# A change to a kernel

A Trainium2 kernel in raw Bass. Each change is traced through the code before it is run; then its result is given, and at the end why.

## The inputs

The reference program's inputs, by name, type and shape:

~~~text
x: float32 [512, 512]
src: int32 [16896]
dst: int32 [16896]
edge_type_2: int32 [16896]
L0_gnn_Wq: float32 [512, 512]
L0_gnn_bq: float32 [512]
L0_gnn_Wk: float32 [512, 512]
L0_gnn_bk: float32 [512]
L0_gnn_Wv: float32 [512, 512]
L0_gnn_bv: float32 [512]
L0_gnn_Wo: float32 [512, 512]
L0_gnn_bo: float32 [512]
L0_gnn_W1: float32 [512, 1024]
L0_gnn_b1: float32 [1024]
L0_gnn_W2: float32 [1024, 512]
L0_gnn_b2: float32 [512]
L0_gnn_g1: float32 [512]
L0_gnn_be1: float32 [512]
L0_gnn_g2: float32 [512]
L0_gnn_be2: float32 [512]
L1_gnn_lin_W: float32 [512, 512]
L1_gnn_lin_b: float32 [512]
L1_gnn_lin_a: float32 [512]
L1_gnn_conv_W1: float32 [2, 512, 512]
L1_gnn_conv_b1: float32 [2, 512]
L1_gnn_conv_a: float32 [2]
L1_gnn_conv_W2: float32 [2, 512, 512]
L1_gnn_conv_b2: float32 [2, 512]
L1_gnn_bn_gamma: float32 [2, 512]
L1_gnn_bn_beta: float32 [2, 512]
L2_gnn_W: float32 [512, 512]
L2_gnn_b: float32 [512]
L3_gnn_basis1: float32 [30, 512, 512]
L3_gnn_att1: float32 [2, 30]
L3_gnn_gate_w1: float32 [2, 512, 1]
L3_gnn_root1: float32 [512, 512]
L3_gnn_bias1: float32 [512]
L3_gnn_basis2: float32 [30, 512, 512]
L3_gnn_att2: float32 [2, 30]
L3_gnn_gate_w2: float32 [2, 512, 1]
L3_gnn_root2: float32 [512, 512]
L3_gnn_bias2: float32 [512]
~~~

## The kernel

This version passes the check below. Parts that the changes do not touch are left out, as marked.

~~~python
from contextlib import ExitStack
import concourse.bass as bass
import numpy as np
from concourse import mybir
F32 = mybir.dt.float32
F32R = mybir.dt.float32r
BF16 = mybir.dt.bfloat16
F16 = mybir.dt.float16
I32 = mybir.dt.int32
ALU = mybir.AluOpType
ACT = mybir.ActivationFunctionType
P = 128
N = 512
D = 512
C = D // P
HEADS = 8
HD = D // HEADS
EDGES = 16896
ECH = EDGES // P
LN_EPS = 1e-5
FIELDS = 2 * C
FBITS = 3
UNIT_BITS = FBITS * (FIELDS - 1)
TOO_MANY = 1.0e6
HOT = 16
FIRST_TILE, TILE_EVERY = 2, 10
TILE_LAG = 8
def act_hots(n):
    return n // 5 * 3 + (0, 0, 1, 1, 2)[n % 5]
def on_act(n):
    return act_hots(n + 1) > act_hots(n)
assert EDGES % P == 0 and FBITS * FIELDS <= 24
BASES = 30
RELS = 2
KB = C * BASES
Q = RELS * C
COLT = 4
UNITS = P // COLT
BATCH = 4
BATCHES = UNITS // BATCH
EARLY_UNITS = 8
WEIGHTS = ("q", "k", "v", "o", "f1a", "f1b", "f2a", "f2b", "lin",
           "c1_0", "c2_0", "c1_1", "c2_1", "gcn", "root1", "root2")
WSLOTS = 4
LAST_READ = {"q": ("q_psum", C), "k": ("k_psum", C), "v": ("v_psum", C), "o": ("o_psum", C),
# ... lines 46 to 48 left out
ROWS = ("bv", "bo", "g1", "be1", "b2", "g2", "be2", "lin_b", "lin_a", "gcn_b", "bias1", "bias2")
RSLOTS = 6
COLS = {}
# ... lines 52 to 54 left out
NCOLS = sum(n for _, n in COLS.values())
def build(nc, x, src, dst, etype, weights, rows, cols, alphas, att, basis, scratch, out):
    with ExitStack() as ctx:
        def sb(name, shape, dt=F32):
            return ctx.enter_context(nc.sbuf_tensor(name, shape, dt))
        names = {}
        def sem(name):
            if name not in names:
                names[name] = ctx.enter_context(nc.semaphore(name))
            return names[name]
        bank = [ctx.enter_context(nc.psum_tensor(f"bank{i}", [P, N], F32)) for i in range(8)]
        def places(first, then):
            with ExitStack() as early:
                a = [early.enter_context(nc.sbuf_tensor(*t)) for t in first]
            return a + [ctx.enter_context(nc.sbuf_tensor(*t)) for t in then]
        xr = sb("xr", [P, C, D])
        hr = sb("hr", [P, C, D])
# ... lines 72 to 76 left out
        vr, adjT, G0_hi, G0_lo = places(
            [("vr", [P, C, D], F32), ("adjT", [P, C, N], F32)],
            [("G0_hi", [P, C, D], F32R), ("G0_lo", [P, C, D], F32R)])
# ... lines 80 to 86 left out
        stage, G1_hi, G1_lo = places(
            [("stage", [P, 2, BATCH, D], F32)],
            [("G1_hi", [P, C, D], F32R), ("G1_lo", [P, C, D], F32R)])
# ... lines 90 to 96 left out
        x_hi, x_lo = gated1_hi, gated1_lo
# ... lines 98 to 118 left out
        def col(name, i=0, n=1):
            at = COLS[name][0]
            return colsb[:, at + i:at + i + n]
        def row(name):
            return rring[:, ROWS.index(name) % RSLOTS, :]
        def weight(name):
            slot = WEIGHTS.index(name) % WSLOTS
            return (wring01 if slot < 2 else wring23)[:, slot % 2, :, :]
        def need_row(eng, name):
            i = ROWS.index(name)
            eng.wait_ge(sem(f"row_slot{i % RSLOTS}_loaded"), 16 * (i // RSLOTS + 1))
        def need_weight(eng, name):
            i = WEIGHTS.index(name)
            eng.wait_ge(sem(f"weight_slot{i % WSLOTS}_loaded"), 16 * (i // WSLOTS + 1))
        def st(use, c, a, b=None):
            return stat[:, use, c, a:(a + 1 if b is None else b)]
        def norms(use, c):
            return 2 * C + 2 * c + use - 1 if use in (2, 3) else use * C + c + 1
        def blk(t, c):
            return slice(c * t, (c + 1) * t)
        with nc.Block() as block:
            @block.sync
            def _(sp):
                for i, e in enumerate((src, dst, etype)):
                    sp.dma_start(edge_i[:, i, :], e).then_inc(sem("edges_loaded"), 16)
                sp.dma_start(xr[:, :, :], x).then_inc(sem("x_loaded"), 16)
                sp.dma_start(colsb[:, :], cols).then_inc(sem("cols_loaded"), 16)
                sp.dma_start(alph[:, :], alphas.partition_broadcast(P)).then_inc(sem("cols_loaded"), 16)
                sp.wait_ge(sem("att_zero"), 1)
                for layer in range(2):
                    for c in range(C):
                        for r in range(RELS):
                            q = r * C + c
                            sp.dma_start(attw[c * BASES:(c + 1) * BASES, layer, q:q + 1],
                                         att[layer, r, :].rearrange("(b a) -> b a", a=1)).then_inc(
                                             sem("att_loaded"), 16)
                for n in range(2 * UNITS + BATCH):
                    if n < 2 * UNITS:
                        if n >= BATCH:
                            sp.wait_ge(sem("basis_used"), n - BATCH + 1)
                        sp.dma_start(bring[0:KB, n % BATCH, :, :], basis[n]).then_inc(
                            sem(f"basis{n % BATCH}_loaded"), 16)
                    if n % BATCH == BATCH - 1 and n >= 2 * BATCH - 1:
                        b = n // BATCH - 1
                        sp.wait_ge(sem("stage_ready"), (b + 1) * BATCH)
                        layer, g = divmod(b, BATCHES)
                        for j in range(COLT):
                            at = j * UNITS + g * BATCH
                            sp.dma_start(scratch[layer, at:at + BATCH, :, :].rearrange("g q o -> q g o"),
                                         stage[32 * j:32 * j + Q, b % 2, :, :]).then_inc(sem(f"w_stored{b % 2}"), 16)
                for c in range(C):
                    sp.wait_ge(sem("rel1_out_sum"), c + 1)
                    sp.dma_start(out[:, c, :], hr[:, c, :]).then_inc(sem("out_stored"), 16)
                sp.wait_ge(sem("out_stored"), 16 * C)
            @block.gpsimd
            def _(pool):
                pool.memset(attw[:, :, :], 0.0).then_inc(sem("att_zero"), 1)
                pool.iota(iota[:, :], [[1, N]], base=0, channel_multiplier=0,
                          allow_small_or_imprecise_dtypes=True).then_inc(sem("iota"), 1)
                pool.memset(zeros[:, :], 0.0).then_inc(sem("zeros"), 1)
                pool.memset(ones[:, :], 1.0).then_inc(sem("ones"), 1)
                pool.memset(ident[:, :], 0.0).then_inc(sem("ident0"), 1)
                pool.wait_ge(sem("ident0"), 1)
                pool.affine_select(out=ident[:, :], in_=ident[:, :], compare_op=ALU.not_equal, fill=1.0,
                                   base=0, pattern=[[-1, P]], channel_multiplier=1).then_inc(sem("ident"), 1)
                for i in range(WSLOTS):
                    pool.dma_start(weight(WEIGHTS[i]), weights[i]).then_inc(sem(f"weight_slot{i}_loaded"), 16)
                for i in range(RSLOTS):
                    pool.dma_start(row(ROWS[i]), rows[i, :].partition_broadcast(P)).then_inc(
                        sem(f"row_slot{i}_loaded"), 16)
                def load_weight(name):
                    i = WEIGHTS.index(name)
                    last, tiles = LAST_READ[WEIGHTS[i - WSLOTS]]
                    pool.wait_ge(sem(last), tiles)
                    pool.dma_start(weight(name), weights[i]).then_inc(sem(f"weight_slot{i % WSLOTS}_loaded"), 16)
                def load_row(name, last):
                    i = ROWS.index(name)
                    pool.wait_ge(sem(last), C)
                    pool.dma_start(row(name), rows[i, :].partition_broadcast(P)).then_inc(
                        sem(f"row_slot{i % RSLOTS}_loaded"), 16)
                def load_w(layer):
                    for par in range(2):
                        pool.wait_ge(sem(f"w_stored{par}"), (layer + 1) * (BATCHES // 2) * COLT * 16)
                    if layer:
                        pool.wait_ge(sem("w_lo"), RELS)
                    else:
                        pool.wait_ge(sem("agg2_psum"), C)
                    pool.dma_start(qkw[:, :, :], scratch[layer]).then_inc(sem("w_loaded"), 16)
                for n in ("f1a", "f1b", "f2a"):
                    load_weight(n)
                load_row("be2", "v")
                load_row("lin_b", "h_plus_bo")
                load_weight("f2b")
                load_row("lin_a", "h1")
                load_row("gcn_b", "h1")
                load_row("bias1", "h1_plus_b2")
                load_weight("lin")
                load_weight("c1_0")
                load_weight("c2_0")
                load_weight("c1_1")
                load_row("bias2", "x1")
                for n in ("c2_1", "gcn", "root1", "root2"):
                    load_weight(n)
                load_w(0)
                load_w(1)
            @block.scalar
            def _(act):
                def root(use, c):
                    act.wait_ge(sem("var_inverse"), norms(use, c))
                    act.activation(st(use, c, 9), st(use, c, 8), ACT.Sqrt).then_inc(sem("rstd"), 1)
                def relu_norm(use, c, done):
                    root(use, c)
                    act.wait_ge(sem(f"nbias{use}"), c + 1)
                    act.activation(hr[:, c, :], xr[:, c, :], ACT.Relu, scale=st(use, c, 9),
                                   bias=st(use, c, 10)).then_inc(sem(done), 1)
                def turn(done, dest, c):
                    act.wait_ge(sem(done + "_psum"), c + 1)
                    act.copy(dest[:, :, blk(P, c)],
                             bank[4 + c % 2][:, :].rearrange("p (f n) -> p f n", f=C)).then_inc(sem(done), 1)
                def take(done, dest, c, bias=0.0, func=ACT.Identity, b=None):
                    act.wait_ge(sem(done + "_psum"), c + 1)
                    act.activation(dest, bank[c % C][:, :], func, bias=bias).then_inc(sem(b or done), 1)
                unit = iter(range(2 * UNITS))
                def stage_units(n):
                    for u in (next(unit) for _ in range(n)):
                        b = u // BATCH
                        act.wait_ge(sem("basis_used"), u + 1)
                        if b >= 2 and u % BATCH == 0:
                            act.wait_ge(sem(f"w_stored{b % 2}"), (b // 2) * COLT * 16)
                        act.copy(stage[:, b % 2, u % BATCH, :], bank[6 + u % 2][:, :]).then_inc(
                            sem("stage_ready"), 1)
                def qk_take(t):
                    which, c = divmod(t, C)
                    if which == 0:
                        act.wait_ge(sem("bq8"), 1)
                        act.wait_ge(sem("q_psum"), c + 1)
                        act.activation(qT[:, c, :], bank[c][:, :], ACT.Identity, scale=HD ** -0.5,
                                       bias=bq8[:, c:c + 1]).then_inc(sem("q"), 1)
                    else:
                        take("k", kT[:, c, :], c, col("bk", c))
                def distances(i):
# ... lines 260 to 262 left out
                    act.activation(distance[:, i % 2, :], iota[:, 0:P], ACT.Abs, scale=-1.0,
                                   bias=dst_lo[:, n:n + 1]).then_inc(sem("distance"), 1)
                my_chunks = [n for n in range(ECH) if on_act(n)]
                for c in range(C):
                    root(0, c)
                for c in range(C):
                    act.wait_ge(sem("nbias0"), c + 1)
                    act.activation(hr[:, c, :], xr[:, c, :], ACT.Relu, scale=st(0, c, 9),
                                   bias=st(0, c, 10)).then_inc(sem("h0"), 1)
                act.wait_ge(sem("edge_step"), 8)
                act.wait_ge(sem("iota"), 1)
# ... lines 274 to 276 left out
                for n in range(ECH):
                    if on_act(n):
# ... lines 279 to 284 left out
                        act.activation(hot_d[:, n % HOT, :], distance[:, i % 2, :], ACT.Relu,
                                       scale=minus_w[:, n:n + 1], bias=weight_f[:, n:n + 1]).then_inc(
                                           sem("act_hot_ready"), 1)
                    t, at = divmod(n - FIRST_TILE - TILE_LAG, TILE_EVERY)
# ... lines 289 to 294 left out
                act.activation(cnt[:, 0, :, :], digits[:, 0:C, :], ACT.Copy,
                               accum_out=tally[:, 0:1]).then_inc(sem("counts0"), 1)
                stage_units(EARLY_UNITS - 4)
                for it in range(2 * C):
                    for half in range(2):
                        act.wait_ge(sem("centred"), 2 * it + half + 1)
                        sc = s01[:, (it % 2) * C + 2 * half:(it % 2) * C + 2 * half + 2, :]
                        act.activation(sc, sc, ACT.Exp).then_inc(sem("exped"), 1)
                    stage_units(BATCH)
                stage_units(4)
                act.wait_ge(sem("pv_used"), 2 * C)
                for c in range(C):
                    act.copy(s0[:, c, :], bank[c][:, :]).then_inc(sem("ao"), 1)
                root(1, 0)
                root(1, 1)
                turn("adjT", adjT, 0)
                turn("adjT", adjT, 1)
                root(1, 2)
                turn("adjT", adjT, 2)
                turn("adjT", adjT, 3)
                root(1, 3)
                for c in range(C):
                    turn("h1T", hT, c)
                for t in range(2 * C):
                    take("ff1", s01[:, t, :], t, col("b1", t), ACT.Relu)
                for c in range(C):
                    root(2, c)
                    relu_norm(3, c, "h2")
                    if c == 1:
                        turn("hT2", hT, 0)
                        turn("hT2", hT, 1)
                turn("hT2", hT, 2)
                turn("hT2", hT, 3)
                def batch_norm(l, c):
                    root(4 + l, c)
                    act.wait_ge(sem(f"bnb{l}"), c + 1)
                    act.activation(s1[:, c, :], s1[:, c, :], ACT.Relu, scale=st(4 + l, c, 10),
                                   bias=st(4 + l, c, 11)).then_inc(sem(f"bn{l}"), 1)
                def x3_hi(c):
                    act.wait_ge(sem("x3_psum"), c + 1)
                    act.copy(x_hi[:, :, blk(P, c)],
                             bank[4 + c % 2][:, :].rearrange("p (f n) -> p f n", f=C)).then_inc(sem("x3_hi"), 1)
                for c in range(C):
                    take("agg0", hT[:, c, :], c)
                for l in range(2):
                    for c in range(C):
                        take(f"c1_{l}", s0[:, c, :], c, col("c1b", l * C + c), b=f"c1_{l}_sum")
                    take(f"c2_{l}", s1[:, 0, :], 0, col("c2b", l * C))
                    take(f"c2_{l}", s1[:, 1, :], 1, col("c2b", l * C + 1))
                    batch_norm(l, 0)
                    take(f"c2_{l}", s1[:, 2, :], 2, col("c2b", l * C + 2))
                    take(f"c2_{l}", s1[:, 3, :], 3, col("c2b", l * C + 3))
                    batch_norm(l, 1)
                    if l == 0:
                        x3_hi(0)
                        batch_norm(0, 2)
                        x3_hi(1)
                        stage_units(2)
                        batch_norm(0, 3)
                        take("agg1", hT[:, 0, :], 0)
                        x3_hi(2)
                        take("agg1", hT[:, 1, :], 1)
                        x3_hi(3)
                        take("agg1", hT[:, 2, :], 2)
                        take("agg1", hT[:, 3, :], 3)
                        stage_units(2)
                    else:
                        stage_units(1)
                        batch_norm(1, 2)
                        stage_units(1)
                        batch_norm(1, 3)
                        stage_units(4)
                act.wait_ge(sem("deg"), 1)
                act.activation(gcn_s[:, :, 2], gcn_s[:, :, 1], ACT.Sqrt).then_inc(sem("dinv"), 1)
                root(6, 0)
                for c in range(C):
                    if c + 1 < C:
                        root(6, c + 1)
                    act.wait_ge(sem("gcn_nb"), c + 1)
                    act.activation(hr[:, c, :], xr[:, c, :], ACT.Relu, scale=gcn_s[:, c, 3:4],
                                   bias=gcn_s[:, c, 4:5]).then_inc(sem("h_gcn"), 1)
                    if c == 0:
                        stage_units(2)
                for c in range(C):
                    take("agg2", hT[:, c, :], c)
                stage_units(2)
                def gates(layer, c):
                    act.wait_ge(sem("gates_psum"), layer * C + c + 1)
                    act.activation(gate[:, layer, c, :], bank[4 + c % 2][:, 0:RELS], ACT.Sigmoid).then_inc(
                        sem("sigmoid"), 1)
                def gated(layer, c):
                    act.wait_ge(sem("sigmoid"), layer * C + c + 1)
                    for rel, g in enumerate((gated0_hi, gated1_hi)):
                        act.activation(g[:, c, :], hr[:, c, :], ACT.Copy,
                                       scale=gate[:, layer, c, rel:rel + 1]).then_inc(sem("gated_hi"), 1)
                def G_hi(layer, rel):
                    for c in range(C):
                        act.wait_ge(sem(f"G{rel}_psum"), layer * C + c + 1)
                        act.copy((G0_hi, G1_hi)[rel][:, c, :], bank[c][:, :]).then_inc(sem("G_hi"), 1)
                def split_w(layer, rel):
                    if layer:
                        act.wait_ge(sem("rel_psum"), C)
                    else:
                        act.wait_ge(sem("basis_used"), 2 * UNITS)
                    act.wait_ge(sem("w_loaded"), 16 * (layer + 1))
                    act.copy(w_hi[:, blk(C, rel), :], qkw[:, blk(C, rel), :]).then_inc(sem("w_hi"), 1)
                relu_norm(7, 0, "h_rel0")
                relu_norm(7, 1, "h_rel0")
                turn("relT0", hT, 0)
                turn("relT0", hT, 1)
                stage_units(2)
                relu_norm(7, 2, "h_rel0")
                stage_units(2)
                relu_norm(7, 3, "h_rel0")
                gates(0, 0)
                gates(0, 1)
                gated(0, 0)
                gated(0, 1)
                stage_units(2)
                turn("relT0", hT, 2)
                turn("relT0", hT, 3)
                gates(0, 2)
                gates(0, 3)
                gated(0, 2)
                gated(0, 3)
                split_w(0, 0)
                G_hi(0, 0)
                split_w(0, 1)
                act.wait_ge(sem("w_stored0"), (BATCHES // 2) * 2 * COLT * 16)
                act.wait_ge(sem("w_stored1"), (BATCHES // 2) * 2 * COLT * 16)
                G_hi(0, 1)
                for c in range(C):
                    if c == C - 1:
                        split_w(1, 0)
                        split_w(1, 1)
                    turn("relT1", hT, c)
                    gates(1, c)
                    gated(1, c)
                G_hi(1, 0)
                G_hi(1, 1)
            @block.vector
            def _(dve):
                steps = [0]
                def step(ins):
                    steps[0] += 1
                    ins.then_inc(sem("dve_step"), 1)
                    return steps[0]
                def after(n):
                    dve.wait_ge(sem("dve_step"), n)
# ... lines 444 to 469 left out
                def norm_stats(use, t, c, width=1):
                    dve.bn_stats(st(use, c, 0, 6), t).then_inc(sem("dve_step"), 1)
                    steps[0] += 1
                    after(steps[0])
                    after(step(dve.bn_aggr(st(use, c, 6, 8), st(use, c, 0, 6))))
                    after(step(dve.tensor_scalar(st(use, c, 7), st(use, c, 7), LN_EPS, None, ALU.add)))
                    dve.reciprocal(st(use, c, 8), st(use, c, 7)).then_inc(sem("var_inverse"), 1)
                def nbias(use, c):
                    dve.wait_ge(sem("rstd"), norms(use, c))
                    dve.tensor_scalar(st(use, c, 10), st(use, c, 6), st(use, c, 9), -1.0, ALU.mult,
                                      ALU.mult).then_inc(sem(f"nbias{use}"), 1)
                def take_v(c):
                    if c == 0:
                        need_row(dve, "bv")
                    dve.wait_ge(sem("v_psum"), c + 1)
                    dve.tensor_tensor(vr[:, c, :], bank[c][:, :], row("bv"), ALU.add).then_inc(sem("v"), 1)
# ... lines 486 to 544 left out
                NH = N // 2
                tmp = softmax_tmp
                def scores_of(it):
                    return s01[:, (it % 2) * C:(it % 2 + 1) * C, :].rearrange("p c (a n) -> p (c a) n", a=2)
# ... lines 549 to 564 left out
                for it in range(2 * C):
# ... lines 566 to 572 left out
                    for half in range(2):
                        heads = sc[:, 4 * half:4 * half + 4, :]
                        dve.tensor_tensor(heads, heads, tmp[:, 0:1, :].to_broadcast([P, 4, NH]),
                                          ALU.subtract).then_inc(sem("centred"), 1)
                    if it + 1 < 2 * C:
                        take_scores(it + 1, 0)
# ... lines 579 to 588 left out
                def affine_norm(use, t, c, g, be, dest, done):
                    dve.wait_ge(sem("var_inverse"), norms(use, c))
                    after(step(dve.scalar_tensor_tensor(t, t, st(use, c, 6), row(g), ALU.subtract, ALU.mult)))
                    dve.wait_ge(sem("rstd"), norms(use, c))
                    dve.scalar_tensor_tensor(dest, t, st(use, c, 9), be, ALU.mult, ALU.add).then_inc(sem(done), 1)
                for c in range(C):
                    dve.wait_ge(sem("hT0_psum"), c + 1)
                    dve.tensor_tensor(hr[:, c, :], hr[:, c, :], row("bo"), ALU.add).then_inc(sem("h_plus_bo"), 1)
                dve.wait_ge(sem("ident"), 1)
                for c in range(C):
# ... lines 599 to 618 left out
                for c in range(C):
                    dve.wait_ge(sem("h0"), c + 1)
                    dve.tensor_tensor(xr[:, c, :], xr[:, c, :], row("be2"), ALU.add).then_inc(sem("x_plus"), 1)
                dve.wait_ge(sem("adjT"), C)
                for c in range(C):
                    dve.tensor_copy(adjT_r[:, c, :], adjT[:, c, :]).then_inc(sem("adjT_r"), 1)
                def split(x, c, done):
                    after(step(dve.tensor_copy(x_hi[:, c, :], x[:, c, :])))
                    dve.tensor_tensor(x_lo[:, c, :], x[:, c, :], x_hi[:, c, :].bitcast(F32),
                                      ALU.subtract).then_inc(sem(done), 1)
                for c in range(C):
                    dve.wait_ge(sem("ff2_psum"), c + 1)
# ... lines 631 to 648 left out
                def batch_scale(l, c):
                    dve.wait_ge(sem("rstd"), norms(4 + l, c))
                    after(step(dve.tensor_scalar(st(4 + l, c, 10), st(4 + l, c, 9), col("gam", l * C + c), None,
                                                 ALU.mult)))
                    after(step(dve.tensor_scalar(st(4 + l, c, 11), st(4 + l, c, 6), st(4 + l, c, 10), -1.0,
                                                 ALU.mult, ALU.mult)))
                    dve.tensor_scalar(st(4 + l, c, 11), st(4 + l, c, 11), col("bet", l * C + c), None,
                                      ALU.add).then_inc(sem(f"bnb{l}"), 1)
                def x3_lo(c):
                    dve.wait_ge(sem("x3_hi"), c + 1)
                    dve.tensor_tensor(x_lo[:, :, blk(P, c)], bank[4 + c % 2][:, :].rearrange("p (f n) -> p f n", f=C),
                                      x_hi[:, :, blk(P, c)].bitcast(F32), ALU.subtract).then_inc(sem("x3"), 1)
                for l in range(2):
                    for c in range(C):
                        dve.wait_ge(sem(f"c1_{l}_sum"), c + 1)
                        after(step(dve.tensor_scalar(vr[:, c, :], s0[:, c, :], 0.0, alph[:, l:l + 1], ALU.min,
                                                     ALU.mult)))
                        dve.scalar_tensor_tensor(s0[:, c, :], s0[:, c, :], 0.0, vr[:, c, :], ALU.max,
                                                 ALU.add).then_inc(sem(f"c1_{l}"), 1)
                    for c in range(C + (2 if l == 0 else 1)):
                        if c < C:
                            dve.wait_ge(sem(f"c2_{l}"), c + 1)
                            norm_stats(4 + l, s1[:, c, :], c)
                        if 1 <= c <= C:
                            batch_scale(l, c - 1)
                        if l == 0 and c >= 2:
                            x3_lo(c - 2)
                for c in range(C + 2):
                    if c < C:
                        dve.wait_ge(sem("x4_psum"), c + 1)
                        dve.tensor_tensor(xr[:, c, :], xr[:, c, :], bank[4 + c % 2][:, :], ALU.add).then_inc(
                            sem("x5"), 1)
                        dve.wait_ge(sem("x5"), c + 1)
                        norm_stats(6, xr[:, c, :], c)
                    if 1 <= c <= C:
                        dve.wait_ge(sem("dinv"), 1)
                        dve.wait_ge(sem("rstd"), norms(6, c - 1))
                        scale, bias = gcn_s[:, c - 1, 3:4], gcn_s[:, c - 1, 4:5]
                        after(step(dve.tensor_scalar(scale, st(6, c - 1, 9), gcn_s[:, c - 1, 2:3], None, ALU.mult)))
                        dve.tensor_scalar(bias, st(6, c - 1, 6), scale, -1.0, ALU.mult, ALU.mult).then_inc(
                            sem("gcn_nb"), 1)
                    if c >= 2:
                        dve.wait_ge(sem("h_gcn"), c - 1)
                        split(hr, c - 2, "h_gcn_parts")
                need_row(dve, "gcn_b")
                for c in range(C):
                    dve.wait_ge(sem("gcn_psum"), c + 1)
                    after(step(dve.scalar_tensor_tensor(s0[:, c, :], bank[c][:, :], gcn_s[:, c, 2:3], row("gcn_b"),
                                                        ALU.mult, ALU.add)))
                    after(step(dve.scalar_tensor_tensor(s1[:, c, :], s0[:, c, :], 0.01, s0[:, c, :], ALU.mult,
                                                        ALU.max)))
                    dve.wait_ge(sem("h_gcn"), c + 1)
                    dve.tensor_tensor(xr[:, c, :], xr[:, c, :], s1[:, c, :], ALU.add).then_inc(sem("x6"), 1)
                    dve.wait_ge(sem("x6"), c + 1)
                    norm_stats(7, xr[:, c, :], c)
# ... lines 704 to 707 left out
                need_row(dve, "bias2")
                def gated_lo(layer, c):
                    for rel, (hi, lo) in enumerate(((gated0_hi, gated0_lo), (gated1_hi, gated1_lo))):
                        dve.wait_ge(sem("gated_hi"), (layer * C + c) * RELS + rel + 1)
                        dve.scalar_tensor_tensor(lo[:, c, :], hr[:, c, :], gate[:, layer, c, rel:rel + 1],
                                                 hi[:, c, :].bitcast(F32), ALU.mult, ALU.subtract).then_inc(
                                                     sem(f"gated{rel}"), 1)
                def G_lo(layer, rel):
                    hi, lo = ((G0_hi, G0_lo), (G1_hi, G1_lo))[rel]
                    for c in range(C):
                        dve.wait_ge(sem("G_hi"), (layer * RELS + rel) * C + c + 1)
                        dve.tensor_tensor(lo[:, c, :], bank[c][:, :], hi[:, c, :].bitcast(F32),
                                          ALU.subtract).then_inc(sem(f"G{rel}"), 1)
                def split_w(layer, rel):
                    dve.wait_ge(sem("w_hi"), layer * RELS + rel + 1)
                    dve.tensor_tensor(w_lo[:, blk(C, rel), :], qkw[:, blk(C, rel), :],
                                      w_hi[:, blk(C, rel), :].bitcast(F32), ALU.subtract).then_inc(
                                          sem("w_lo"), 1)
                dve.wait_ge(sem("gcn_psum"), C)
# ... lines 727 to 733 left out
                for c in range(C):
                    dve.wait_ge(sem("h_rel0"), c + 1)
                    dve.tensor_tensor(xr[:, c, :], xr[:, c, :], row("bias2"), ALU.add).then_inc(
                        sem("x_plus_bias2"), 1)
                G_lo(0, 1)
                dve.wait_ge(sem("gated0"), C)
                dve.wait_ge(sem("gated1"), C)
                for c in range(C):
                    dve.wait_ge(sem("rel_psum"), c + 1)
                    after(step(dve.tensor_tensor(hr[:, c, :], bank[c][:, :], row("bias1"), ALU.add)))
                    dve.tensor_scalar(hr[:, c, :], hr[:, c, :], 0.0, None, ALU.max).then_inc(sem("rel0_out"), 1)
                    if c:
                        gated_lo(1, c - 1)
                split_w(1, 0)
                split_w(1, 1)
                gated_lo(1, C - 1)
                G_lo(1, 0)
                G_lo(1, 1)
                dve.wait_ge(sem("gated0"), 2 * C)
                dve.wait_ge(sem("gated1"), 2 * C)
                dve.wait_ge(sem("x_plus_bias2"), C)
                for c in range(C):
                    dve.wait_ge(sem("rel_psum"), C + c + 1)
                    dve.tensor_tensor(hr[:, c, :], bank[c][:, :], xr[:, c, :], ALU.add).then_inc(
                        sem("rel1_out_sum"), 1)
            @block.tensor
            def _(pe):
                def turn(src, c, ready, done, free=None):
                    pe.wait_ge(sem(ready), c + 1)
                    if c >= 2:
                        pe.wait_ge(sem(done), c - 1)
                    elif free:
                        pe.wait_ge(sem(free), C)
                    for f in range(C):
                        mm = pe.transpose(bank[4 + c % 2][:, blk(P, f)], src[:, c, blk(P, f)], ident[:, :])
                    mm.then_inc(sem(done + "_psum"), 1)
                unit = iter(range(2 * UNITS))
                def units(n):
                    for u in (next(unit) for _ in range(n)):
                        if u == 0:
                            pe.wait_ge(sem("att_loaded"), 16 * 2 * Q)
                        if u == 1:
                            pe.wait_ge(sem("packed"), 2)
                        if u >= 2:
                            pe.wait_ge(sem("stage_ready"), u - 1)
                        pe.wait_ge(sem(f"basis{u % BATCH}_loaded"), 16 * (u // BATCH + 1))
                        for j in range(COLT):
                            mm = pe.matmul(bank[6 + u % 2][32 * j:32 * j + 32, :], attw[0:KB, u // UNITS, :],
                                           bring[0:KB, u % BATCH, j, :], start=True, stop=True,
                                           tile_position=(0, 32 * j))
                        mm.then_inc(sem("basis_used"), 1)
                IN_PAIRS = [(c, k) for pair in ((0, 1), (2, 3)) for k in range(C) for c in pair]
                BY_TILE = [(c, k) for c in range(C) for k in range(C)]
                ALL_BANKS = [(c, k) for k in range(C) for c in range(C)]
                def products(lhs, rhs, ready, done, order=IN_PAIRS, kn=C, cs=range(C), t0=0):
                    seen = 0
                    for c, k in order:
                        if c not in cs:
                            continue
                        need = max(k, c) + 1
                        if ready and need > seen:
                            pe.wait_ge(sem(ready), need + t0)
                            seen = need
                        mm = pe.matmul(bank[c][:, :], lhs(k, c), rhs(k, c), start=(k == 0), stop=(k == kn - 1))
                        if k == kn - 1:
                            mm.then_inc(sem(done), 1)
                def stage_T(wname, rhs, ready, done, **kw):
                    need_weight(pe, wname)
                    w = weight(wname)
                    products(lambda k, c: w[:, k, blk(P, c)], lambda k, c: rhs[:, k, :], ready, done, **kw)
                def stage_row(wname, lhs, ready, done, **kw):
                    need_weight(pe, wname)
                    w = weight(wname)
                    products(lambda k, c: lhs[:, k, blk(P, c)], lambda k, c: w[:, k, :], ready, done, **kw)
                def aggregate(ready, done, order=IN_PAIRS, cs=range(C)):
                    def both(dt, counts):
                        seen = 0
                        for c, k in order:
# ... lines 812 to 858 left out
                pe.wait_ge(sem("tally"), 1)
                pe.wait_ge(sem("stage_ready"), 4)
                pe.matmul(bank[6][0:1, 0:1], tally[:, 3:4], ones[:, :], start=True, stop=True).then_inc(
                    sem("tally_sum"), 1)
# ... lines 863 to 884 left out
                NH = N // 2
                pe.wait_ge(sem("k"), C)
                pe.wait_ge(sem("cols_loaded"), 32)
                def scores(it):
                    half_n, m = divmod(it, C)
                    for q in range(4):
                        h0 = 4 * (q // 2) + q % 2
                        at = HD * (q % 2)
                        if it or q >= 2:
                            pe.wait_ge(sem("scores"), it * 4 + q - 1)
                        for a in range(2):
                            t = (h0 + 2 * a) // 2
                            mm = pe.matmul(bank[4 + q % 2][:, blk(NH, a)], kT[at:at + HD, t, blk(P, m)],
                                           qT[at:at + HD, t, blk(NH, half_n)], start=True, stop=True)
                        mm.then_inc(sem("scores_psum"), 1)
                scores(0)
                units(EARLY_UNITS - 4)
                for it in range(2 * C):
                    if it + 1 < 2 * C:
                        scores(it + 1)
                    units(BATCH)
                    if it == 2 * C - 1:
                        units(4)
                    half_n, m = divmod(it, C)
                    sc = s01[:, (it % 2) * C:(it % 2 + 1) * C, :].rearrange("p c (a n) -> p (c a) n", a=2)
                    pe.wait_ge(sem("probs"), it + 1)
                    for h in range(HEADS):
                        at = HD * (h % 2)
                        mm = pe.matmul(bank[h // 2][at:at + HD, blk(NH, half_n)], vr[:, m, blk(HD, h)],
                                       sc[:, h, :], start=(m == 0), stop=(m == C - 1), skip_group_check=True)
                    mm.then_inc(sem("pv_used"), 1)
                stage_row("o", s0, "ao", "o_psum")
                for c in range(C):
                    turn(qT, c, "adj", "adjT")
                for c in range(C):
                    turn(vr, c, "h1", "h1T", "adjT")
                pe.wait_ge(sem("h1T"), C)
                stage_T("f1a", hT, None, "ff1_psum", order=BY_TILE)
                stage_T("f1b", hT, "ff1", "ff1_psum", order=BY_TILE)
                need_weight(pe, "f2a")
                need_weight(pe, "f2b")
# ... lines 926 to 952 left out
                def aggregate_column(c):
                    pe.wait_ge(sem("x3"), c + 1)
                    aggregate(None, "agg1_psum", order=BY_TILE, cs=(c,))
# ... lines 956 to 982 left out
                def gates(layer, c):
                    pe.wait_ge(sem(f"relT{layer}"), c + 1)
                    for k in range(C):
                        mm = pe.matmul(bank[4 + c % 2][:, 0:RELS], hT[:, k, blk(P, c)],
                                       col(f"gw{layer + 1}", k * RELS, RELS), start=(k == 0), stop=(k == C - 1))
                    mm.then_inc(sem("gates_psum"), 1)
                def G(layer, rel, ks):
                    parts = ((gated0_hi, gated0_lo), (gated1_hi, gated1_lo))[rel]
                    def rounds(dt, counts):
                        for k in ks:
                            pe.wait_ge(sem(f"gated{rel}"), layer * C + k + 1)
                            for f in range(C):
                                if k == 0 and (rel or layer):
                                    pe.wait_ge(sem("G0" if rel else "rel0_out"), (layer * C if rel else 0) + f + 1)
                                for i, g in enumerate(parts):
                                    mm = pe.matmul(bank[f][:, :], g[:, k, blk(P, f)].bitcast(dt),
                                                   counts[:, rel, k, :], start=(k == 0 and i == 0),
                                                   stop=(k == C - 1 and i == 1))
                                if k == C - 1:
                                    mm.then_inc(sem(f"G{rel}_psum"), 1)
                    with pe.If(fits < 1):
                        rounds(F32, cnt)
                    with pe.Else():
                        pe.wait_ge(sem("cnt_r"), RELS)
                        rounds(F32R, cnt_r)
                def rel_tile(layer, c):
                    w = weight(f"root{layer + 1}")
                    pe.wait_ge(sem("G1"), layer * C + c + 1)
                    for k in range(C):
                        pe.matmul(bank[c][:, :], hT[:, k, blk(P, c)], w[:, k, :], start=(k == 0), stop=False)
                    if c == 0:
                        pe.wait_ge(sem("w_lo"), RELS * (layer + 1))
                        pe.wait_ge(sem("G1"), (layer + 1) * C)
                    for rel, (g_hi, g_lo) in enumerate(((G0_hi, G0_lo), (G1_hi, G1_lo))):
                        for k in range(C):
                            for a, b in ((g_hi, w_hi), (g_hi, w_lo), (g_lo, w_hi)):
                                mm = pe.matmul(bank[c][:, :], a[:, k, blk(P, c)], b[:, rel * C + k, :],
                                               start=False, stop=(rel == 1 and k == C - 1 and a is g_lo))
                    mm.then_inc(sem("rel_psum"), 1)
                def turn_rel(layer, ready, c, free):
                    if c >= 2:
                        pe.wait_ge(sem("sigmoid"), layer * C + c - 1)
                    turn(hr, c, ready, f"relT{layer}", free)
                turn_rel(0, "h_rel0", 0, "x5")
                turn_rel(0, "h_rel0", 1, "x5")
                units(4)
                gates(0, 0)
                gates(0, 1)
                units(2)
                turn_rel(0, "h_rel0", 2, None)
                turn_rel(0, "h_rel0", 3, None)
                gates(0, 2)
                gates(0, 3)
                G(0, 0, range(C))
                G(0, 1, range(C))
                need_weight(pe, "root1")
                rel_tile(0, 0)
                rel_tile(0, 1)
                for c in range(C - 1):
                    turn_rel(1, "rel0_out", c, "sigmoid")
                    gates(1, c)
                    if c + 2 < C:
                        rel_tile(0, c + 2)
                G(1, 0, (0,))
                turn_rel(1, "rel0_out", C - 1, None)
                gates(1, C - 1)
                G(1, 0, range(1, C))
# ... lines 1050 to 1053 left out
def _chunked(w):
    return np.ascontiguousarray(w.reshape(C, P, -1).transpose(1, 0, 2))
def kernel(**inputs):
# ... lines 1057 to 1083 left out
    args = [nc.dram_tensor(f"in_{k}", a.shape, mybir.dt.from_np(a.dtype), kind="ExternalInput").ap()
            for k, a in arrays.items()]
    scratch = nc.dram_tensor("w_scratch", (2, P, Q, D), F32, kind="Internal").ap()
    out = nc.dram_tensor("out_0", (P, C, D), F32, kind="ExternalOutput").ap()
# ... lines 1088 to 1091 left out
~~~

## The check

Each version is built for the chip and then run in the instruction-level simulator with its race detector on. The run must end, and the outputs must be finite and agree with the reference within bounds. A version can fail by a data race, a semaphore race, a deadlock, NaN or inf, wrong values, a read of memory that it has not written, or a refusal by the build. The simulator fills memory that was never written with NaN and refuses most reads of bytes that still belong to an earlier tile.

## Change 1, to the kernel above

~~~diff
--- before.py
+++ after.py
@@ -301,7 +301,7 @@
                         sc = s01[:, (it % 2) * C + 2 * half:(it % 2) * C + 2 * half + 2, :]
                         act.activation(sc, sc, ACT.Exp).then_inc(sem("exped"), 1)
                     stage_units(BATCH)
-                stage_units(4)
+                stage_units(2)
                 act.wait_ge(sem("pv_used"), 2 * C)
                 for c in range(C):
                     act.copy(s0[:, c, :], bank[c][:, :]).then_inc(sem("ao"), 1)
@@ -313,20 +313,20 @@
                 turn("adjT", adjT, 2)
                 turn("adjT", adjT, 3)
                 root(1, 3)
+                stage_units(2)
                 for c in range(C):
                     turn("h1T", hT, c)
                 for t in range(2 * C):
                     take("ff1", s01[:, t, :], t, col("b1", t), ACT.Relu)
                 for c in range(C):
                     root(2, c)
-                    relu_norm(3, c, "h2")
-                    if c == 1:
+                    if c == C - 1:
                         turn("hT2", hT, 0)
                         turn("hT2", hT, 1)
+                    relu_norm(3, c, "h2")
                 turn("hT2", hT, 2)
                 turn("hT2", hT, 3)
                 def batch_norm(l, c):
-                    root(4 + l, c)
                     act.wait_ge(sem(f"bnb{l}"), c + 1)
                     act.activation(s1[:, c, :], s1[:, c, :], ACT.Relu, scale=st(4 + l, c, 10),
                                    bias=st(4 + l, c, 11)).then_inc(sem(f"bn{l}"), 1)
@@ -341,16 +341,20 @@
                         take(f"c1_{l}", s0[:, c, :], c, col("c1b", l * C + c), b=f"c1_{l}_sum")
                     take(f"c2_{l}", s1[:, 0, :], 0, col("c2b", l * C))
                     take(f"c2_{l}", s1[:, 1, :], 1, col("c2b", l * C + 1))
+                    root(4 + l, 0)
+                    root(4 + l, 1)
                     batch_norm(l, 0)
                     take(f"c2_{l}", s1[:, 2, :], 2, col("c2b", l * C + 2))
+                    root(4 + l, 2)
+                    batch_norm(l, 1)
                     take(f"c2_{l}", s1[:, 3, :], 3, col("c2b", l * C + 3))
-                    batch_norm(l, 1)
                     if l == 0:
+                        batch_norm(0, 2)
+                        root(4, 3)
                         x3_hi(0)
-                        batch_norm(0, 2)
                         x3_hi(1)
+                        batch_norm(0, 3)
                         stage_units(2)
-                        batch_norm(0, 3)
                         take("agg1", hT[:, 0, :], 0)
                         x3_hi(2)
                         take("agg1", hT[:, 1, :], 1)
@@ -359,11 +363,11 @@
                         take("agg1", hT[:, 3, :], 3)
                         stage_units(2)
                     else:
-                        stage_units(1)
                         batch_norm(1, 2)
+                        root(5, 3)
                         stage_units(1)
                         batch_norm(1, 3)
-                        stage_units(4)
+                        stage_units(5)
                 act.wait_ge(sem("deg"), 1)
                 act.activation(gcn_s[:, :, 2], gcn_s[:, :, 1], ACT.Sqrt).then_inc(sem("dinv"), 1)
                 root(6, 0)
@@ -373,6 +377,8 @@
                     act.wait_ge(sem("gcn_nb"), c + 1)
                     act.activation(hr[:, c, :], xr[:, c, :], ACT.Relu, scale=gcn_s[:, c, 3:4],
                                    bias=gcn_s[:, c, 4:5]).then_inc(sem("h_gcn"), 1)
+                    act.wait_ge(sem("h_gcn"), c + 1)
+                    act.copy(x_hi[:, c, :], hr[:, c, :]).then_inc(sem("h_gcn_hi"), 1)
                     if c == 0:
                         stage_units(2)
                 for c in range(C):
@@ -390,7 +396,7 @@
                 def G_hi(layer, rel):
                     for c in range(C):
                         act.wait_ge(sem(f"G{rel}_psum"), layer * C + c + 1)
-                        act.copy((G0_hi, G1_hi)[rel][:, c, :], bank[c][:, :]).then_inc(sem("G_hi"), 1)
+                        act.copy((G0_hi, G1_hi)[rel][:, c, :], bank[rel * C + c][:, :]).then_inc(sem("G_hi"), 1)
                 def split_w(layer, rel):
                     if layer:
                         act.wait_ge(sem("rel_psum"), C)
@@ -398,21 +404,29 @@
                         act.wait_ge(sem("basis_used"), 2 * UNITS)
                     act.wait_ge(sem("w_loaded"), 16 * (layer + 1))
                     act.copy(w_hi[:, blk(C, rel), :], qkw[:, blk(C, rel), :]).then_inc(sem("w_hi"), 1)
-                relu_norm(7, 0, "h_rel0")
-                relu_norm(7, 1, "h_rel0")
+                def relu7(c):
+                    act.wait_ge(sem("nbias7"), c + 1)
+                    act.activation(hr[:, c, :], xr[:, c, :], ACT.Relu, scale=st(7, c, 9),
+                                   bias=st(7, c, 10)).then_inc(sem("h_rel0"), 1)
+                root(7, 0)
+                root(7, 1)
+                relu7(0)
                 turn("relT0", hT, 0)
+                root(7, 2)
+                relu7(1)
+                stage_units(2)
                 turn("relT0", hT, 1)
-                stage_units(2)
-                relu_norm(7, 2, "h_rel0")
-                stage_units(2)
-                relu_norm(7, 3, "h_rel0")
+                root(7, 3)
+                relu7(2)
                 gates(0, 0)
                 gates(0, 1)
                 gated(0, 0)
+                relu7(3)
                 gated(0, 1)
                 stage_units(2)
                 turn("relT0", hT, 2)
                 turn("relT0", hT, 3)
+                stage_units(2)
                 gates(0, 2)
                 gates(0, 3)
                 gated(0, 2)
@@ -424,13 +438,12 @@
                 act.wait_ge(sem("w_stored1"), (BATCHES // 2) * 2 * COLT * 16)
                 G_hi(0, 1)
                 for c in range(C):
-                    if c == C - 1:
-                        split_w(1, 0)
-                        split_w(1, 1)
                     turn("relT1", hT, c)
                     gates(1, c)
                     gated(1, c)
+                split_w(1, 0)
                 G_hi(1, 0)
+                split_w(1, 1)
                 G_hi(1, 1)
             @block.vector
             def _(dve):
@@ -665,14 +678,17 @@
                                                      ALU.mult)))
                         dve.scalar_tensor_tensor(s0[:, c, :], s0[:, c, :], 0.0, vr[:, c, :], ALU.max,
                                                  ALU.add).then_inc(sem(f"c1_{l}"), 1)
-                    for c in range(C + (2 if l == 0 else 1)):
+                    for c in range(C + 1):
                         if c < C:
                             dve.wait_ge(sem(f"c2_{l}"), c + 1)
                             norm_stats(4 + l, s1[:, c, :], c)
-                        if 1 <= c <= C:
+                        if l == 0 and c == C:
+                            x3_lo(0)
+                        if c:
                             batch_scale(l, c - 1)
-                        if l == 0 and c >= 2:
-                            x3_lo(c - 2)
+                    if l == 0:
+                        for c in range(1, C):
+                            x3_lo(c)
                 for c in range(C + 2):
                     if c < C:
                         dve.wait_ge(sem("x4_psum"), c + 1)
@@ -688,8 +704,9 @@
                         dve.tensor_scalar(bias, st(6, c - 1, 6), scale, -1.0, ALU.mult, ALU.mult).then_inc(
                             sem("gcn_nb"), 1)
                     if c >= 2:
-                        dve.wait_ge(sem("h_gcn"), c - 1)
-                        split(hr, c - 2, "h_gcn_parts")
+                        dve.wait_ge(sem("h_gcn_hi"), c - 1)
+                        dve.tensor_tensor(x_lo[:, c - 2, :], hr[:, c - 2, :], x_hi[:, c - 2, :].bitcast(F32),
+                                          ALU.subtract).then_inc(sem("h_gcn_parts"), 1)
                 need_row(dve, "gcn_b")
                 for c in range(C):
                     dve.wait_ge(sem("gcn_psum"), c + 1)
@@ -716,7 +733,7 @@
                     hi, lo = ((G0_hi, G0_lo), (G1_hi, G1_lo))[rel]
                     for c in range(C):
                         dve.wait_ge(sem("G_hi"), (layer * RELS + rel) * C + c + 1)
-                        dve.tensor_tensor(lo[:, c, :], bank[c][:, :], hi[:, c, :].bitcast(F32),
+                        dve.tensor_tensor(lo[:, c, :], bank[rel * C + c][:, :], hi[:, c, :].bitcast(F32),
                                           ALU.subtract).then_inc(sem(f"G{rel}"), 1)
                 def split_w(layer, rel):
                     dve.wait_ge(sem("w_hi"), layer * RELS + rel + 1)
@@ -744,10 +761,10 @@
                     dve.tensor_scalar(hr[:, c, :], hr[:, c, :], 0.0, None, ALU.max).then_inc(sem("rel0_out"), 1)
                     if c:
                         gated_lo(1, c - 1)
+                gated_lo(1, C - 1)
                 split_w(1, 0)
+                G_lo(1, 0)
                 split_w(1, 1)
-                gated_lo(1, C - 1)
-                G_lo(1, 0)
                 G_lo(1, 1)
                 dve.wait_ge(sem("gated0"), 2 * C)
                 dve.wait_ge(sem("gated1"), 2 * C)
@@ -782,7 +799,7 @@
                                            bring[0:KB, u % BATCH, j, :], start=True, stop=True,
                                            tile_position=(0, 32 * j))
                         mm.then_inc(sem("basis_used"), 1)
-                IN_PAIRS = [(c, k) for pair in ((0, 1), (2, 3)) for k in range(C) for c in pair]
+                IN_PAIRS = [(c, k) for k in range(C) for c in (0, 1)] + [(c, k) for c in (2, 3) for k in range(C)]
                 BY_TILE = [(c, k) for c in range(C) for k in range(C)]
                 ALL_BANKS = [(c, k) for k in range(C) for c in range(C)]
                 def products(lhs, rhs, ready, done, order=IN_PAIRS, kn=C, cs=range(C), t0=0):
@@ -904,7 +921,7 @@
                         scores(it + 1)
                     units(BATCH)
                     if it == 2 * C - 1:
-                        units(4)
+                        units(2)
                     half_n, m = divmod(it, C)
                     sc = s01[:, (it % 2) * C:(it % 2 + 1) * C, :].rearrange("p c (a n) -> p (c a) n", a=2)
                     pe.wait_ge(sem("probs"), it + 1)
@@ -916,6 +933,7 @@
                 stage_row("o", s0, "ao", "o_psum")
                 for c in range(C):
                     turn(qT, c, "adj", "adjT")
+                units(2)
                 for c in range(C):
                     turn(vr, c, "h1", "h1T", "adjT")
                 pe.wait_ge(sem("h1T"), C)
@@ -992,10 +1010,10 @@
                         for k in ks:
                             pe.wait_ge(sem(f"gated{rel}"), layer * C + k + 1)
                             for f in range(C):
-                                if k == 0 and (rel or layer):
-                                    pe.wait_ge(sem("G0" if rel else "rel0_out"), (layer * C if rel else 0) + f + 1)
+                                if k == 0 and layer and not rel:
+                                    pe.wait_ge(sem("rel0_out"), f + 1)
                                 for i, g in enumerate(parts):
-                                    mm = pe.matmul(bank[f][:, :], g[:, k, blk(P, f)].bitcast(dt),
+                                    mm = pe.matmul(bank[rel * C + f][:, :], g[:, k, blk(P, f)].bitcast(dt),
                                                    counts[:, rel, k, :], start=(k == 0 and i == 0),
                                                    stop=(k == C - 1 and i == 1))
                                 if k == C - 1:
@@ -1007,7 +1025,7 @@
                         rounds(F32R, cnt_r)
                 def rel_tile(layer, c):
                     w = weight(f"root{layer + 1}")
-                    pe.wait_ge(sem("G1"), layer * C + c + 1)
+                    pe.wait_ge(sem("G0"), layer * C + c + 1)
                     for k in range(C):
                         pe.matmul(bank[c][:, :], hT[:, k, blk(P, c)], w[:, k, :], start=(k == 0), stop=False)
                     if c == 0:
@@ -1024,22 +1042,24 @@
                         pe.wait_ge(sem("sigmoid"), layer * C + c - 1)
                     turn(hr, c, ready, f"relT{layer}", free)
                 turn_rel(0, "h_rel0", 0, "x5")
+                units(2)
                 turn_rel(0, "h_rel0", 1, "x5")
-                units(4)
                 gates(0, 0)
                 gates(0, 1)
                 units(2)
                 turn_rel(0, "h_rel0", 2, None)
                 turn_rel(0, "h_rel0", 3, None)
+                units(2)
                 gates(0, 2)
                 gates(0, 3)
+                pe.wait_ge(sem("stage_ready"), 2 * UNITS)
                 G(0, 0, range(C))
                 G(0, 1, range(C))
                 need_weight(pe, "root1")
                 rel_tile(0, 0)
                 rel_tile(0, 1)
                 for c in range(C - 1):
-                    turn_rel(1, "rel0_out", c, "sigmoid")
+                    turn_rel(1, "rel0_out", c, "G1")
                     gates(1, c)
                     if c + 2 < C:
                         rel_tile(0, c + 2)
~~~

### Trace

1. Hunks in order.
- ACT: `stage_units(4)` becomes 2 before `pv_used`, plus 2 after `root(1, 3)` (banks 6/7, `stage`).
- ACT: the `hT2` turns 0 and 1 move from after c=1 to after `root(2, 3)`.
- ACT: the `root` calls leave `batch_norm` and are placed by hand, with `x3_hi` and `stage_units` reordered.
- ACT: new `x_hi` copy of `hr` with `h_gcn_hi`.
- ACT: `G_hi` reads `bank[rel * C + c]`.
- ACT: `relu7`, roots, gates, gated and stages reordered; `split_w(1, *)` moves after the relT1 loop.
- DVE: `x3_lo` reordered; `x_lo` waits `h_gcn_hi`; `G_lo` uses the new banks; `split_w(1, *)` reordered.
- PE: `IN_PAIRS` changed; units moved; `stage_ready` wait of 64; G of rel 1 in banks 4 to 7; `rel_tile` waits G0; `turn_rel(1, ..)` free semaphore becomes G1.

2. Unit counts. ACT after the early 8 (4 of them in unprinted lines): 8 + 8·4 = 40, then 2 (42), 2 (44), l=0 gives 2+2 (48), l=1 gives 1+5 (54), gcn 2+2 (58), rel 2+2+2 (64). The old total was also 64. PE replaces 4 by 2+2, and its last block 4+2 by 2+2+2. The counts match.

3. Can u=42, 43 block? PE waits `stage_ready` 41 and 42; ACT has staged 42 before `pv_used`. SP loads basis 42 and 43 before its n=43 store wait of `stage_ready` 40. ACT then waits `basis_used` 44, which PE reaches after the adjT turns, and ACT has already served `turn("adjT", adjT, 3)`. `root(1, 3)` needs only DVE. At u=40, `w_stored0` must reach 5·64, and batch 8 is stored once 36 units are staged. No cycle.

4. hT2. PE transposes of tiles 0 and 1 need two tiles of the relu output. ACT now finishes c=0..2 and `root(2, 3)` first. Each `relu_norm(3, c)` waits on `nbias3` c+1 and `var_inverse` 8+2c+2, all DVE. The DVE body (631-648) and PE body (926-952) are left out. What ACT newly does before the hT2 copies is c=2 and `root(2, 3)`; the visible head of that DVE loop waits only `ff2_psum`. A hold-up would need a wait on hT2, or on something behind it, inside that loop, and none is printed.

5. Batch norm, l=0. DVE: stats 0, stats 1, scale 0, stats 2, scale 1, stats 3, scale 2, x3_lo(0), scale 3, x3_lo(1..3). ACT: root 0, root 1 (`var_inverse` 18, set by stats 1 ahead of scale 0), bn 0, take 2, root 2 (19), bn 1 (`bnb0` 2, after stats 2), take 3, bn 2 (`bnb0` 3, after stats 3, which needs `c2_0` 4: already given), root 3 (20), x3_hi(0), x3_hi(1), bn 3. Scale 3 sits behind x3_lo(0), which needs x3_hi(0), and that precedes bn 3 on ACT. Could x3_hi(1) need x3_lo(1)? It needs x3 tile 1 in bank 5, which needs at most bn 2 and, if a column aggregate stands between, x3 at 1, which x3_lo(0) gives. Then `x3_hi(2)` needs bank 4 free, x3 at 1. It closes. The rstd order remains 17, 18, 19, 20, so `norms(4, c)` names the right tile.

6. l=1: bn 2 needs `bnb1` 3, then root 3, then u=48, bn 3, then five units. bn 3 depends only on `c2_1` 4 and DVE. If PE issues up to u=51 early, it waits `stage_ready` 50; ACT reaches that after bn 3 without needing PE beyond u=48 and u=49. At l=0, u=44 and 45 need `stage_ready` 43 and 44, and 44 are staged.

7. GCN. `act.copy(x_hi[:, c, :], hr[:, c, :])` follows a wait on `h_gcn` c+1, so the same-engine read after write is ordered. Is x_hi still being read? ACT has taken all four `agg1_psum`, which follow the aggregate's matmuls, and the DVE x3_lo reads precede those. x_lo is written after `h_gcn_hi`, hence after the same point. DVE at c=2 waits `h_gcn_hi` 1; ACT reaches it through root(6,0), root(6,1) and `gcn_nb` 1, all issued by DVE by iteration 1. Root(6,2) comes from stats 2, ahead of that wait. The F32R output of an ACT copy from fp32 is the form `x3_hi` uses, now with an SBUF source; the values equal the rounding the subtraction assumes, since x_lo subtracts whatever x_hi holds.

8. Layer 7. ACT: root 0, root 1, relu 0, turn 0, root 2, relu 1, stage 58/59, turn 1, root 3, relu 2, gates 0, 1, gated 0, relu 3, gated 1, stage 60/61, turns 2, 3, stage 62/63, gates 2, 3. PE: turn 0, units 58/59 (needs `stage_ready` 58: present), turn 1 (`h_rel0` 2), gates 0, 1, units 60/61 (60 staged), turn 2 (`sigmoid` 1, `h_rel0` 3), turn 3 (`h_rel0` 4), units 62/63 (62 staged), gates 2, 3, wait 64. Every wait is met by an earlier ACT item. DVE lines 704 to 707 are unprinted, but either placement of `nbias(7, c)` is served, as root c+1 precedes relu c; an immediate nbias 0 only needs root 0.

9. gated(0,0) now precedes relu 3. Could it overwrite bytes DVE still reads in the gcn loop? `root(7, 3)` waited `var_inverse` 32, issued after x6 of tile 3 was waited for, so the DVE reads of s0 and s1 are done.

10. Banks 4 to 7 for G(0,1). Banks 6/7: `stage_ready` 64 covers ACT's reads. Banks 4/5 held gates(0,2) and gates(0,3): G(0,0) at k=3 waits `gated0` 4, behind `gated_hi` and `sigmoid` 4. Free. The Trainium skill's PSUM page puts a collision at bank × quadrant, so ACT on bank 0..3 beside PE on 4..7 is clean.

11. rel_tile(0,0): bank 0 is overwritten after G0 at 1, whose DVE increment follows both G_hi and G_lo reads. Before the G products it waits `w_lo` 2 and G1 4. turn_rel(1,0) into bank 4 waits G1 4: DVE has finished banks 4 to 7. Turn 2 waits `sigmoid` 5 and relT1 1. hT block c is rewritten only after `rel0_out` c+1, thus after rel_tile(0, c).

12. Layer 1. G(1,0) f waits `rel0_out` f+1, so bank f is drained. G(1,1) in bank 4/5 follows G(1,0)'s `gated0` 8, hence `sigmoid` 8. `split_w(1, 0)` waits `rel_psum` 4 before G_hi(1,0) rewrites G0_hi and before w_hi changes. DVE follows the same order: w_lo 3, G0, w_lo 4, G1. rel_tile(1,c) waits G0 4+c+1; tile 0 waits `w_lo` 4 and G1 8. G1_hi over `stage` is still behind both `w_stored` waits. Lines 1050-1053 are left out.

13. `IN_PAIRS`: (0,k),(1,k) interleaved, then (2,0..3), (3,0..3). Needs run 1, 2, ..., 4; `done` increments keep the order 0, 1, 2, 3. Each bank gets one start at k=0 and one stop. Bank 2 is entered with ready at 4, stricter than before. `aggregate` is partly unprinted; its order argument keeps k ascending per bank.

14. Weighing: no fault was found. The riskiest new access is G(0,1) writing banks 6 and 7, closed by `pe.wait_ge(sem("stage_ready"), 2 * UNITS)`, with banks 4/5 closed by `gated0` at 4. The remaining doubt is the unprinted DVE and PE code around hT2 and x3. The forecast is a pass.

Verdict before the run: it passes the check (chance of passing: 87 in 100).

### Result

The version passed the check.

## Why change 1 passed

A near version deadlocked:

~~~text
DeadlockException: Deadlock detected!
simulate(): machine quiescent with 22 timeline(s) still parked — deadlock:
  core 0 I-1029: parked on SemWait { wait: SyncWait { sync_type: semaphore, id: 180, ant_name: Some("bnb0"), wait_mode: sem_ge_imm, wait_value: Some(3), wait_reg: None }, receive_overhead_ns: 8 }
  core 0 I-227: parked on SemWait { wait: SyncWait { sync_type: semaphore, id: 109, ant_name: Some("basis_used"), wait_mode: sem_ge_imm, wait_value: Some(47), wait_reg: None }, receive_overhead_ns: 0 }
[cut]
~~~

From that version to this one:

~~~diff
--- before.py
+++ after.py
@@ -679,12 +679,15 @@
                         dve.scalar_tensor_tensor(s0[:, c, :], s0[:, c, :], 0.0, vr[:, c, :], ALU.max,
                                                  ALU.add).then_inc(sem(f"c1_{l}"), 1)
-                    for c in range(C + (2 if l == 0 else 1)):
+                    for c in range(C + 1):
                         if c < C:
                             dve.wait_ge(sem(f"c2_{l}"), c + 1)
                             norm_stats(4 + l, s1[:, c, :], c)
-                        if 1 <= c <= C:
+                        if l == 0 and c == C:
+                            x3_lo(0)
+                        if c:
                             batch_scale(l, c - 1)
-                        if l == 0 and c >= 2:
-                            x3_lo(c - 2)
+                    if l == 0:
+                        for c in range(1, C):
+                            x3_lo(c)
                 for c in range(C + 2):
                     if c < C:
~~~

The place that could most easily have broken is the l=0 batch norm. ACT now runs `batch_norm(0, 2)`, which waits for `bnb0` at 3, before `x3_hi(0)`. On DVE, `x3_lo(0)` waits for `x3_hi` at 1. The third `bnb0` increment comes from `batch_scale(0, 2)`, so that call has to stand ahead of `x3_lo(0)`.

In this version it does. Scale 2 is issued at c=3, and `if l == 0 and c == C: x3_lo(0)` comes at c=4. Scale 3 follows, and ACT needs it only at `batch_norm(0, 3)`, after `x3_hi(0)` and `x3_hi(1)`.

The near version kept `if l == 0 and c >= 2: x3_lo(c - 2)`, so `x3_lo(0)` stood at c=2, before scale 2. DVE then waited for `x3_hi` 1 while ACT waited for `bnb0` 3. I-1029 is parked on exactly that value. I-227, on `basis_used` 47, is likely SP's basis load at n=50, a bystander. The old kernel could keep the early `x3_lo(0)` because its ACT issued `x3_hi(0)` before `batch_norm(0, 2)`.

The rule, that two in-order queues must not each wait for something behind the other's wait, follows from the code and the message.

On a chip. No chip run of this version is shown, and a pass in the simulator leaves that open.

The trace in hindsight. The forecast was right. Step 5 decided it: it lists both queues, puts scale 2 ahead of `x3_lo(0)`, and sees that scale 3 behind it is needed only at bn 3. One step is false. Step 13 says bank 2 is entered "with ready at 4, stricter than before"; the old order also finished k=0..3 of banks 0 and 1 first, so it too entered bank 2 at 4, and only the mixing of banks 2 and 3 changed. Step 4 (hT2), step 5 on what x3 tile 1 needs, step 7 on `aggregate`, and step 8 on lines 704 to 707 rested on left-out code; the pass settles those for the simulator.

To carry over. When a wait is moved earlier on one in-order engine queue, list the partner engine's queue and check that the increment it needs is not behind a wait for something the first engine issues later.
